# A change to a kernel

A Trainium2 kernel in raw Bass. Each change is traced through the code before it is run; then its result is given, and at the end why.

## The inputs

From the reference program:

~~~python
kernel_name = 'mk_sandwich_d1_jaxref_r8_4e9f6f'
~~~

The reference program's inputs, by name, type and shape:

~~~text
L0_attn_x: float32 [8, 256, 256]
L0_attn_w_down_q: float32 [192, 256]
L0_attn_b_down_q: float32 [192]
L0_attn_w_up_q: float32 [256, 192]
L0_attn_b_up_q: float32 [256]
L0_attn_w_down_kv: float32 [64, 256]
L0_attn_b_down_kv: float32 [64]
L0_attn_w_up_k: float32 [256, 64]
L0_attn_b_up_k: float32 [256]
L0_attn_w_up_v: float32 [256, 64]
L0_attn_b_up_v: float32 [256]
L0_attn_wq_r: float32 [256, 192]
L0_attn_bq_r: float32 [256]
L0_attn_wk_r: float32 [256, 64]
L0_attn_bk_r: float32 [256]
L0_attn_wo: float32 [256, 256]
L0_attn_bo: float32 [256]
L0_ffn_router_w: float32 [8, 256]
L0_ffn_gate_up_proj: float32 [8, 256, 1024]
L0_ffn_down_proj: float32 [8, 512, 256]
L0_ffn_shared_gate_w: float32 [256, 512]
L0_ffn_shared_up_w: float32 [256, 512]
L0_ffn_shared_down_w: float32 [512, 256]
~~~

## The kernel

This version passes the check below. Parts that the changes do not touch are left out, as marked.

~~~python
from contextlib import ExitStack
import numpy as np
import concourse.bass as bass
from concourse import mybir
F32 = mybir.dt.float32
BF16 = mybir.dt.bfloat16
I32 = mybir.dt.int32
ALU = mybir.AluOpType
ACT = mybir.ActivationFunctionType
AX = mybir.AxisListType
ds = bass.ds
P = 128
B, S, D = 8, 256, 256
NH, HD = 16, 16
DQ, DKV = 192, 64
E, I = 8, 512
NT = B * S // P
TB = S // P
KT = D // P
# ... lines 20 to 25 left out
NPART = 3
# ... lines 27 to 29 left out
K_SLOTS = (0, 0, 0, 1, 1, 2)
Q_SLOTS = (0, 1, 2, 0, 1, 0)
NSLOT = len(K_SLOTS)
ROWS = NSLOT * HD
MROWS = ROWS + NPART
HT = P // HD
WARM_ONES = 54
WLEN = KT * 2 * I + (I // P) * D
C_ID, C_TRI, C_ROPE, C_SEL = 0, 128, 256, 512
# ... lines 39 to 45 stand in the diff
    t = np.zeros((P, C_END), np.float32)
    t[:, C_ID:C_ID + P] = np.eye(P)
# ... lines 48 to 55 left out
    for top in SIDE.values():
        for f in range(ROT):
            t[top + f, C_ROPE:C_ROPE + S] = cos[:, f // 2]
# ... lines 59 to 70 stand in the diff
    x_tok = nc.dram_tensor("x_tok", [NT * P, D], F32, kind="Internal").ap()
    x_sc = nc.dram_tensor("x_sc", [NT * P, D], F32, kind="Internal").ap()
    y_exp = nc.dram_tensor("y_exp", [NR * P, D], F32, kind="Internal").ap()
    with ExitStack() as ctx:
        def sb(name, shape, dt=F32):
            return ctx.enter_context(nc.sbuf_tensor(name, shape, dt))
        def sem(name):
            return ctx.enter_context(nc.semaphore(name))
        wall = sb("wall", [P, E + 1, WLEN])
        x_sb = sb("x_sb", [P, NT, D])
        cst = sb("cst", [P, C_END])
        wd_sb = sb("wd_sb", [P, KT, D])
        wq_sb = sb("wq_sb", [P, KT, 2 * D])
        wkv_sb = sb("wkv_sb", [P, 3 * D])
        wrp_sb = sb("wrp_sb", [P, KT, P])
# ... lines 86 to 92 stand in the diff
        pv = sb("pv", [P, 4096])
        spare3 = wall[:, E - 3, :]
# ... lines 95 to 98 left out
        qf = spare[:, 0:512].rearrange("p (m c) -> p m c", m=2)
# ... lines 100 to 102 left out
        ctT = (spare[:, 2048:2560].rearrange("p (k c) -> p k c", k=KT),
# ... lines 104 to 111 left out
        parts = {"q": sb("parts_q", [P, NPART, 2, S], BF16), "k": sb("parts_k", [P, NPART, 2, S], BF16)}
        full = {"q": qf, "k": kf}
        nmax = sb("nmax", [P, 2, TB, NH // 2])
# ... lines 115 to 161 left out
        def xr(j, n=1):
            t = (spare if j < HOME else pv)[:, D * j:D * (j + n)]
# ... lines 164 to 169 stand in the diff
        cmp_h = flat_parts["k"].bitcast(F32)[:, 0:EARLY * (NT - 1)].rearrange("p (n k) -> p n k", n=EARLY)
        bank = [ctx.enter_context(nc.psum_tensor(f"bank{i}", [P, 512], F32)) for i in range(8)]
        st_bank, sm_bank, av_bank, w0, w1, w2 = bank[0:2], bank[2:4], bank[4], bank[5], bank[6], bank[7]
# ... lines 173 to 175 left out
            return (bank[6], bank[4])[n]
# ... lines 177 to 191 stand in the diff
            in_stats in_aggr in_var in_rstd at_stats at_aggr at_var at_rstd
# ... lines 193 to 197 left out
        sm = {n: sem(n) for n in names}
        def counted(value):
            return not isinstance(value, int) or value > 0
        block = ctx.enter_context(nc.Block())
        NLOAD = 3
        MOVED = {"A_R": 2, "A_T": 2, "A_Q": 3, "A_QK": 4, "M1": 4, "A_ev0": 6, "A_ev1": 6,
                 "A_khigh": 8, "A_qhigh": 8, "N_v": 9,
                 "M0": 12}
# ... lines 206 to 230 stand in the diff
            ahead = AHEAD[name.split("_")[0]]
# ... lines 232 to 242 stand in the diff
                steps[name](int(n), int(n) % 2)
        def run_slot(b, par, head, steps, order, last, behind):
# ... lines 245 to 263 left out
        def run_attention(eng, head, steps, order, last, behind=lambda *_: None):
# ... lines 265 to 271 stand in the diff
                run_slot(b, b % 2, head, steps, order, last, behind)
        def nothing(*_):
# ... lines 274 to 304 left out
        @block.sync
# ... lines 306 to 341 stand in the diff
            def xn2_store(b, par):
# ... lines 343 to 389 left out
            steps = {"A_stack": stack(0), "N_stack": stack(1), "E_store": xn2_store, "SM": nothing,
# ... lines 391 to 411 left out
        def _(pool):
            pool.memset(neg_half[:, :], -0.5).then_inc(sm["setup_pool"], 1)
            pool.memset(inv_e[:, :], float(np.exp(-1.0))).then_inc(sm["setup_pool"], 1)
            pool.wait_ge(sm["setup_pool"], 2)
            def power(name, count, out_ap, in_ap, n):
                if counted(count):
                    pool.wait_ge(sm[f"{name}_var"], count)
# ... lines 419 to 447 stand in the diff
                if counted(2 * b + half):
                    pool.wait_ge(sm["mT_ps"], 2 * b + half)
# ... lines 450 to 452 left out
                pool.tensor_tensor(res, src, mparts[:, :, 0, :], ALU.subtract).then_inc(sm["m_parts"], 1)
# ... lines 454 to 462 left out
            steps = {
# ... lines 464 to 466 left out
                "A_klow": lambda b, par: low("k", b), "A_qlow": lambda b, par: low("q", b),
# ... lines 468 to 477 stand in the diff
                     15: ("D_power2",)}
# ... lines 479 to 532 left out
            for c in (HALF - 2, HALF - 1):
# ... lines 534 to 547 stand in the diff
                                  .rearrange("p (n c) -> p n c", c=P),
                                  ones_bf[0:MROWS - ROWS, :].unsqueeze(1)
                                  .to_broadcast([MROWS - ROWS, NH * S // P, P])).then_inc(sm["ones_rows"], 16)
            def xnT_copy(b, par):
                act.wait_ge(sm["xnT_ps"], b + 1)
                act.activation(xnT, two(xnT_bank(b)), ACT.Copy).then_inc(sm["xnT_sb"], 1)
            def ct_copy(b, par):
# ... lines 555 to 557 left out
                if b == 0:
                    act.wait_ge(sm["wd_in"], 32)
                for m in range(2):
                    act.activation(ctT[par][:, m, :], two(ct_bank(b))[:, m, :], ACT.Identity, bias=bcol[:, m:m + 1]
                                   ).then_inc(sm["ct_sb"], 1)
            def qk_copy(m):
# ... lines 564 to 603 stand in the diff
                    act.wait_ge(sm["m_rows0"], 16 * (b + 1))
# ... lines 605 to 607 left out
# ... lines 608 to 614 stand in the diff
                if counted(2 * b):
# ... lines 616 to 624 left out
            def aT_copy(b, par):
# ... lines 626 to 629 left out
            def xn2T_copy(b, par):
# ... lines 631 to 633 left out
                act.activation(xn2T[:, :, :], two(router_bank(b)), ACT.Copy).then_inc(sm["xn2T_sb"], 1)
            steps = {
                "B_xnT": xnT_copy, "B_ct": ct_copy, "A_ev0": qk_copy(0), "A_ev1": qk_copy(1),
                "A_khigh": first_high, "A_qhigh": lambda b, par: high("q", b),
# ... lines 638 to 648 stand in the diff
            def xT_copy(seq, p):
                act.wait_ge(sm["xT_ps"], seq + 1)
                act.activation(xT[:, p, :], fx[:, 0:KT * P], ACT.Copy).then_inc(sm["xT_sb"], 1)
# ... lines 652 to 682 left out
        def _(dve):
# ... lines 684 to 696 stand in the diff
                    dve.memset(v_aug[:, p, :, :, HD:2 * HD], 1.0).then_inc(sm["setup_dve"], 1)
# ... lines 698 to 701 left out
                dve.sem_inc(sm["passed"], 1)
# ... lines 703 to 705 left out
            def a_stats(b, par):
# ... lines 707 to 716 left out
            def a_norm(b, par):
# ... lines 718 to 721 left out
                for t in range(TB):
                    dve.scalar_tensor_tensor(xn[:, t, :], tiles(t), mv["in"][:, t, 0:1],
                                             rstd["in"][:, t:t + 1].to_broadcast([P, D]),
                                             ALU.subtract, ALU.mult).then_inc(sm["xn_ready"], 1)
            def rope(b, par):
                dve.wait_ge(sm["r_ps"], b + 1)
                if counted(b):
# ... lines 729 to 747 stand in the diff
                    dve.wait_ge(sm["attn_w2"], 16 * 4)
                dve.wait_ge(sm["v_ps"], b + 1)
# ... lines 750 to 759 stand in the diff
                                  ALU.max, negate=True).then_inc(sm["sm_max"], 1)
            def divide(t):
                def f(b, par):
                    dve.wait_ge(sm["avT_ps"], 2 * b + t + 1)
                    o = w2[:, :].rearrange("p (h c) -> p h c", c=2 * HD)
                    dve.reciprocal(rec[:, :], o[:, :, HD]).then_inc(sm["rec_ready"], 1)
                    dve.wait_ge(sm["rec_ready"], 2 * b + t + 1)
                    if counted(b):
                        dve.wait_ge(sm["aT_ps"], b)
                    dve.tensor_tensor(a_sb[:, t, :].rearrange("p (h c) -> p h c", c=HD), o[:, :, 0:HD],
                                      rec[:, :].unsqueeze(2).to_broadcast([P, NH, HD]), ALU.mult
                                      ).then_inc(sm["a_ready"], 1)
# ... lines 772 to 794 left out
            def d_xn2(b, par):
# ... lines 796 to 801 left out
                for t in range(TB):
                    dve.scalar_tensor_tensor(xn2[:, t, :], tiles(t), mv2[:, TB * b + t, 0:1],
                                             rstd2[:, TB * b + t:TB * b + t + 1].to_broadcast([P, D]),
                                             ALU.subtract, ALU.mult).then_inc(sm["xn2_ready"], 1)
            def d_router(b, par):
                dve.wait_ge(sm["rt_ps"], b + 1)
                dve.tensor_copy(logits[:, ds(TB * b, TB), :],
# ... lines 809 to 816 stand in the diff
                     6: ("D_div0",), 8: ("D_div1", "B_norm",), 9: ("N_v",), 11: ("D_y",),
# ... lines 818 to 900 left out
            def way_back(n, par):
                chain(dve.scalar_tensor_tensor(base[:, :], base[:, :], float(P), low[:, :], ALU.mult, ALU.add))
# ... lines 903 to 910 stand in the diff
                dve.tensor_scalar(xr(j)[:, 0, :], x_sb[:, j, :], mv2[:, j, 0:1], gain[:, j:j + 1],
                                  ALU.subtract, ALU.mult).then_inc(sm["xr_ready"], 1)
# ... lines 913 to 957 left out
                dve.sem_inc(sm["passed"], 1)
# ... lines 959 to 961 left out
                dve.sem_inc(sm["passed"], 1)
# ... lines 963 to 971 left out
        def _(pe):
            ident = cst[:, C_ID:C_ID + P]
            def products(out_ap, pairs):
                for n, (lhsT, rhs) in enumerate(pairs):
                    last = pe.matmul(out_ap, lhsT, rhs, start=(n == 0), stop=(n == len(pairs) - 1))
                return last
            def turn(out_ap, in_ap):
                return pe.transpose(out_ap, in_ap, ident)
            def warm_bf(b, par):
# ... lines 981 to 999 stand in the diff
                        last = turn(two(xnT_bank(b))[:, k, P * t:P * t + P], xn[:, t, P * k:P * k + P])
                last.then_inc(sm["xnT_ps"], 1)
            def a_ct(b, par):
                if b == 0:
                    pe.wait_ge(sm["wd_in"], 32)
# ... lines 1005 to 1016 left out
            def a_rope(b, par):
                if b == 0:
                    pe.wait_ge(sm["attn_w"], 16 * NLOAD)
                if b == 1 or b == 2:
                    pe.wait_ge(sm["k_sb"], 2 * b)
                pe.wait_ge(sm["ct_sb"], 2 * b + 2)
                products(w0[:, 0:S], [(wrp_sb[:, k, :], ctT[par][:, k, :]) for k in range(KT)]
# ... lines 1024 to 1033 stand in the diff
                              start=(m == 0), stop=False, skip_group_check=True)
            def a_qk(b, par):
                pe.wait_ge(sm["rope_sb"], b + 1)
                qr, kr = slice(0, DKV), slice(DKV, P)
# ... lines 1038 to 1042 left out
                pe.matmul(two(w1)[:, 0, :], cst[qr, C_SEL:C_SEL + P], rope_t[qr, :],
# ... lines 1044 to 1070 stand in the diff
                    if b == B - 1:
                        pe.wait_ge(sm["k_sb"], 2 * B)
# ... lines 1073 to 1083 left out
            def quad(b, par, g):
                pe.wait_ge(sm["exp_done"], NH * b + QUAD * g + QUAD)
                if g % 2 == 0:
                    if counted(2 * b + g // 2):
# ... lines 1088 to 1093 stand in the diff
                                         v_aug[:, par, k, QUAD * g + c, :],
                                         probs[g % 2][:, c, S * k:S * k + S],
                                         start=(k == 0), stop=(k == TB - 1))
                last.then_inc(sm["av_done"], 1)
# ... lines 1098 to 1103 stand in the diff
                    pe.wait_ge(sm["m_rows1"], 16 * (b + 1))
                if counted(NH * b + h - 1):
# ... lines 1106 to 1113 stand in the diff
                    return
# ... lines 1115 to 1119 left out
                def f(b, par):
                    if t == 0:
                        pe.wait_ge(sm["o_copied"], 2 * b + 2)
                        if b == B - 2:
                            pe.wait_ge(sm["mT_sb"], 2 * B - 1)
                        elif b == B - 1:
                            pe.wait_ge(sm["y_ready"], b)
                        elif b >= 1:
                            pe.wait_ge(sm["logits_sb"], b)
                        else:
                            pe.wait_ge(sm["mT_sb"], 4)
                    else:
                        pe.wait_ge(sm["a_ready"], 2 * b + 1)
                    for g in range(4):
                        last = turn(w2[:, P * g:P * g + P], o_sb[:, g, P * t:P * t + P])
                    last.then_inc(sm["avT_ps"], 1)
# ... lines 1136 to 1163 left out
            def d_router(b, par):
                pe.wait_ge(sm["xn2T_sb"], b + 1)
                for t in range(TB):
# ... lines 1167 to 1173 stand in the diff
                     "M1": lambda b, par: m_turn(b, par, 1), "D_avT0": av_turn(0), "D_avT1": av_turn(1),
# ... lines 1175 to 1223 left out
            def gate_and_up(seq, p, kind):
                w, _ = gate_up_of(kind, seq)
# ... lines 1226 to 1237 left out
                def f(s, p):
                    if k == 0:
                        pe.wait_ge(sm["w_in"], 16 * (2 * (E - LATE) + 3))
                        pe.wait_ge(sm["xT_sb"], s + 1)
                        pe.wait_ge(sm["sm_max"], NH * B)
                    last = pe.matmul((fg, fu)[r][:, :], xT[:, p, P * k:P * k + P],
                                     wall[:, E, 2 * I * k + I * r:2 * I * k + I * r + I],
                                     start=(k == 0), stop=(k == KT - 1))
                    if k == KT - 1:
                        last.then_inc(sm[("g_ps", "u_ps")[r]], 1)
                return f
            def shared_half(r):
                def f(s, p):
                    pe.wait_ge(sm["xT_sb"], s + 1)
                    pe.wait_ge(sm[("sg_sb", "h_sb")[r]], s)
                    products((fg, fu)[r][:, :], [(xT[:, p, P * k:P * k + P],
                                                  wall[:, E, 2 * I * k + I * r:2 * I * k + I * r + I])
                                                 for k in range(KT)]).then_inc(sm[("g_ps", "u_ps")[r]], 1)
# ... lines 1256 to 1284 left out
            def body(seq, n, p, kinds):
# ... lines 1286 to 1291 left out
                _, w = gate_up_of(kind, seq)
# ... lines 1293 to 1301 left out
def kernel(**inputs):
# ... lines 1303 to 1318 left out
    wkv = np.concatenate([padded(head_minor(g["L0_attn_w_up_k"].T), P - DKV),
                          padded(head_minor(unturned(wk_r)), P - DKV),
                          padded(g["L0_attn_w_up_v"].T, P - DKV)], 1)
# ... lines 1322 to 1332 stand in the diff
        "x": g["L0_attn_x"].reshape(B * S, D),
# ... lines 1334 to 1355 left out
~~~

## The check

Each version is built for the chip and then run in the instruction-level simulator with its race detector on. The run must end, and the outputs must be finite and agree with the reference within bounds. A version can fail by a data race, a semaphore race, a deadlock, NaN or inf, wrong values, a read of memory that it has not written, or a refusal by the build. The simulator fills memory that was never written with NaN and refuses most reads of bytes that still belong to an earlier tile.

## Change 1, to the kernel above

~~~diff
--- before.py
+++ after.py
@@ -39,7 +39,8 @@
 C_DESC, C_TILE, C_LE, C_LT, C_ROW, C_NUM = 640, 648, 664, 728, 792, 793
 ROT = 10
 SIDE = {"q": 0, "k": DKV}
-C_END = C_NUM + P
+C_EVEN, C_ODD, C_SELH = C_NUM + P, C_NUM + P + 1, C_NUM + P + 2
+C_END = C_SELH + P
 def head_minor(a):
     return np.moveaxis(a.reshape(*a.shape[:-1], -1, HT, HD), -1, -2).reshape(a.shape)
 def constants():
@@ -59,12 +60,15 @@
             t[top + ROT + f, C_ROPE:C_ROPE + S] = sin[:, f // 2] * (1 if f % 2 else -1)
             for r in (f, ROT + f):
                 t[top + r, C_SEL + HT * f] = 1.0
+                t[top + r, C_SELH + f] = 1.0
     t[:, C_DESC:C_DESC + E] = E - np.arange(E)
     t[:, C_TILE:C_TILE + NT] = P * np.arange(NT)
     t[:, C_LE:C_LE + E * E] = (np.arange(E)[None, :] <= np.arange(E)[:, None]).reshape(-1)
     t[:, C_LT:C_LT + E * E] = (np.arange(E)[None, :] < np.arange(E)[:, None]).reshape(-1)
     t[:, C_ROW] = np.arange(P)
     t[:, C_NUM:C_NUM + P] = np.arange(P)
+    t[:, C_EVEN] = np.arange(P) // HD % 2 == 0
+    t[:, C_ODD] = np.arange(P) // HD % 2 == 1
     return t
 def program(nc, x, const, w_down, w_q, w_kv, w_rope, w_out, w_router, bias_col, bias_v, bias_o,
             gate_up, down, sh_gate, sh_up, sh_down, out):
@@ -86,7 +90,7 @@
         rope_t = sb("rope_t", [P, S])
         wo_sb = sb("wo_sb", [P, KT, D])
         wr_sb = sb("wr_sb", [P, KT, E])
-        bcol = sb("bcol", [P, 12])
+        bcol = sb("bcol", [P, 20])
         bv_sb = sb("bv_sb", [P, D])
         bo_sb = sb("bo_sb", [P, D])
         stacks = sb("stacks", [P, 2, 2, NH, S], BF16)
@@ -164,6 +168,14 @@
             return t.rearrange("p (n c) -> p n c", n=n)
         lows = [wq_sb[:, k, D * c:D * (c + 1)].bitcast(BF16).rearrange("p (n r) -> p n r", n=4)
                 for k in range(KT) for c in range(2)]
+        early = wall[:, E - 4, :]
+        qh, kh_even, kh_odd = (early[:, 512 * n:512 * n + 512].rearrange("p (m c) -> p m c", m=2) for n in range(3))
+        parts_1 = {k: early[:, 1536 + 768 * n:2304 + 768 * n].bitcast(BF16).rearrange("p (a m c) -> p a m c", a=NPART, m=2)
+                   for n, k in enumerate("qk")}
+        wq_h = wall[:, E - 5, 0:512].rearrange("p (k c) -> p k c", k=KT)
+        wk_h = wall[:, E - 5, 512:768]
+        def parts_of(k, b):
+            return parts_1[k] if b == 1 else parts[k]
         flat_parts = {k: parts[k][:, :, :, :].rearrange("p a b c -> p (a b c)") for k in "qk"}
         in_tile = flat_parts["q"][:, 0:NT * NR].rearrange("p (n t) -> p n t", n=NT)
         in_tile2 = flat_parts["q"][:, NT * NR:3 * NT * NR].rearrange("p (n a t) -> p n a t", n=NT, a=2)
@@ -177,15 +189,22 @@
         def two(t):
             return t[:, :].rearrange("p (a c) -> p a c", a=2)
         def xnT_bank(b):
-            return {1: st_bank[0], 2: av_bank}.get(b, w0)
+            return av_bank if b == 1 else w0
         def ct_bank(b):
-            return st_bank[1] if b == 1 else w1
+            return w2 if b == 1 else w1
+        def v_bank(b):
+            return st_bank[1] if b == 0 else w1
+        def first_bank(u):
+            return (sm_bank[0], sm_bank[1], av_bank)[u % 3]
+        def first_head(u):
+            half, n = u // 8, u % 8
+            return half, 2 * (n % 4) + n // 4
         def m_bank(b, half):
             return w0 if (b, half) == (B - 1, 1) else w2
         def router_bank(b):
             return w1 if b in (B - 3, B - 2) else w2
         names = """passed x0_in x1_in x2_in x_in wd_in attn_w attn_w2 const_in ones_rows
-            xn_ready xnT_ps xnT_sb ct_ps ct_sb r_ps rope_sb qk_ps k_sb q_sb v_ps v_ready kh qh k_res q_res km qm kl ql stacked0 stacked1
+            hw_sb hqk_ps hq_sb hk_sb xn_ready xnT_ps xnT_sb ct_ps ct_sb r_ps rope_sb qk_ps k_sb q_sb v_ps v_ready kh qh k_res q_res km qm kl ql stacked0 stacked1
             sm_ps sm_max m_parts mT_ps mT_sb m_rows0 m_rows1 st_ready exp_done av_done o_copied
             avT_ps rec_ready a_ready aT_ps aT_sb wo_ps y_ready yn_ready x1_ready xn2_ready xn2_out
             xn2T_ps xn2T_sb rt_ps logits_sb setup_pool setup_dve bias_sum id_ready
@@ -206,25 +225,31 @@
         AHEAD = {"B": 3, "A": 2, "N": 1, "M0": 1, "M1": 0, "C": 0, "D": -1, "E": -2}
         PROLOGUE = ((0, "O_rows W_ones B_stats B_power B_norm B_xnT"),
                     (1, "B_stats B_power B_norm"),
-                    (0, "B_ct A_ones A_R A_T A_Q A_QK"),
+                    (0, "A_ones B_ct"),
                     (1, "B_xnT"),
-                    (0, "A_ev0 F0_khigh F0_qhigh F0_kres F0_qres A_ev1 F0_kmid F0_qmid F0_klow F0_qlow"),
+                    (0, "H_w A_R A_T A_Q A_QK H_Q H_QK A_ev0 A_ev1 A_khigh A_qhigh H_q0 H_k0 A_kres A_kmid"),
                     (1, "B_ct"),
-                    (0, "F0_stack A_stack N_v W_stacks"),
-                    (2, "B_stats B_power B_norm"),
-                    (0, "F1_khigh F1_qhigh F1_kres S0 S1 F1_qres"),
-                    (1, "A_R A_T"),
-                    (0, "F1_kmid F1_qmid F1_klow"),
-                    (1, "A_Q"),
-                    (0, "S2 S3 F1_qlow N_stack"),
+                    (0, "A_qres A_qmid H_q1 A_klow A_qlow A_stack S0 S1 S2"),
+                    (1, "A_R"),
+                    (0, "S3"),
+                    (1, "A_T A_Q"),
+                    (0, "S4 H_k1 S5"),
                     (1, "A_QK"),
-                    (2, "B_xnT"),
-                    (0, "S4 S5 S6 S7 W_max M0 W_rows"),
-                    (1, "A_ev0 F0_khigh F0_qhigh F0_kres F0_qres A_ev1 F0_kmid F0_qmid F0_klow F0_qlow"),
-                    (1, "A_stack F1_khigh F1_qhigh F1_kres F1_qres"))
-        FIRST_ROW = {0: ((1, "F1_kmid F1_qmid F1_klow F1_qlow"), (2, "B_ct B_ct1"))}
-        def split_of(b, m=1):
-            return 2 * b + m + 1 if b < 2 else b + 3
+                    (0, "S6 S7 N_v S8 S9"),
+                    (1, "A_ev0 A_ev1"),
+                    (0, "S10 M0 S11"),
+                    (2, "B_stats B_power"),
+                    (1, "A_khigh A_qhigh A_kres A_qres A_kmid A_qmid A_klow A_qlow A_stack"),
+                    (0, "S12 S13"),
+                    (2, "B_norm B_xnT"),
+                    (0, "S14 S15"))
+        FIRST_ROW = {0: ((2, "B_ct B_ct1"),)}
+        def place(h):
+            return 2 * (h % HT) + h // HT
+        def half_of(t, m):
+            return t.rearrange("p (h m) c -> p h m c", m=2)[:, :, m, :]
+        def stacked_of(m, b):
+            return ("stacked0", b + 1) if m == 0 or b < 2 else ("stacked1", b - 1)
         def exists(b):
             return not isinstance(b, int) or 0 <= b < B
         def step_of(steps, name, b, par):
@@ -232,11 +257,11 @@
             if exists(b + ahead):
                 steps[name](b + ahead, (par + ahead) % 2)
         def units(b, h):
-            if not (isinstance(b, int) and b == 0):
+            if b:
                 return ((1, h),)
-            if h < 4:
-                return (0, 2 * h + 8), (0, 2 * h + 9)
-            return ((1, h - 4),) if h < 12 else ((1, 2 * h - 16), (1, 2 * h - 15))
+            if h < 6:
+                return ()
+            return ((1, 2 * h - 12), (1, 2 * h - 11)) if h < 12 else ((1, h),)
         def play(steps, text):
             for word in text.split():
                 name, n = word.split(":")
@@ -265,7 +290,7 @@
             for n, names in PROLOGUE:
                 for name in names.split():
                     if name[0] == "S":
-                        steps["SM"](0, 0, int(name[1]))
+                        steps["SM"](0, 0, int(name[1:]))
                     elif name in steps:
                         steps[name](n, n % 2)
             for b in range(B):
@@ -306,36 +331,42 @@
         def _(sp):
             x_t = x.rearrange("(n p) d -> p n d", p=P)
             sp.dma_start(x_sb[:, 0:TB, :], x_t[:, 0:TB, :]).then_inc(sm["x0_in"], 16)
-            sp.dma_start(cst[:, :], const).then_inc(sm["const_in"], 16)
-            sp.dma_start(wd_sb[:, :, :], w_down.rearrange("(k p) n -> p k n", p=P)).then_inc(sm["wd_in"], 16)
-            sp.dma_start(bcol[:, :], bias_col).then_inc(sm["wd_in"], 16)
+            sp.dma_start(cst[:, C_ID:C_ID + P], const[:, C_ID:C_ID + P]).then_inc(sm["const_in"], 16)
             sp.dma_start(x_sb[:, TB:2 * TB, :], x_t[:, TB:2 * TB, :]).then_inc(sm["x1_in"], 16)
-            sp.dma_start(wkv_sb[:, :], w_kv).then_inc(sm["attn_w"], 16)
-            sp.dma_start(wrp_sb[:, :, :], w_rope.rearrange("(k p) n -> p k n", p=P)).then_inc(sm["attn_w"], 16)
-            sp.dma_start(wq_sb[:, :, :], w_q.rearrange("(k p) n -> p k n", p=P)).then_inc(sm["attn_w"], 16)
+            sp.dma_start(cst[:, C_ID + P:C_END], const[:, C_ID + P:C_END]).then_inc(sm["const_in"], 16)
             sp.dma_start(x_sb[:, 2 * TB:3 * TB, :], x_t[:, 2 * TB:3 * TB, :]).then_inc(sm["x2_in"], 16)
             sp.dma_start(bv_sb[:, :], bias_v.partition_broadcast(P)[:, 0, :]).then_inc(sm["attn_w2"], 16)
             sp.dma_start(bo_sb[:, :], bias_o.partition_broadcast(P)[:, 0, :]).then_inc(sm["attn_w2"], 16)
             sp.dma_start(wo_sb[:, :, :], w_out.rearrange("(k p) n -> p k n", p=P)).then_inc(sm["attn_w2"], 16)
             sp.dma_start(wr_sb[:, :, :], w_router.rearrange("(k p) n -> p k n", p=P)).then_inc(sm["attn_w2"], 16)
             sp.dma_start(x_sb[:, 3 * TB:NT, :], x_t[:, 3 * TB:NT, :]).then_inc(sm["x_in"], 16)
+            def whole(b):
+                for part in range(NPART):
+                    for side, key, slots, sems in ((1, "k", K_SLOTS, ("kh", "km", "kl")),
+                                                   (0, "q", Q_SLOTS, ("qh", "qm", "ql"))):
+                        sp.wait_ge(sm[sems[part]], b + 1)
+                        for r, slot in enumerate(slots):
+                            if slot == part:
+                                sp.dma_start(
+                                    stacks[HD * r:HD * r + HD, b, side, :, :].rearrange("d h c -> d (h c)"),
+                                    parts_of(key, b)[:, part, :, :],
+                                ).then_inc(sm["stacked0"], 16)
             def stack(m):
                 def f(b, par):
-                    before = NH * (b - 2) + 8 * (m + 1)
-                    if counted(before):
-                        sp.wait_ge(sm["st_ready"], before)
-                        sp.sem_inc(sm["passed"], 1)
-                    first = b == 0 and m == 0
+                    if b < 2:
+                        if m == 0:
+                            whole(b)
+                        return
+                    sp.wait_ge(sm["st_ready"], NH * (b - 2) + 8 * (m + 1))
+                    sp.sem_inc(sm["passed"], 1)
                     for side, key, slots, sems in ((1, "k", K_SLOTS, ("kh", "km", "kl")),
                                                    (0, "q", Q_SLOTS, ("qh", "qm", "ql"))):
                         for part in range(NPART):
-                            if first and key == "q" and part < 2:
-                                continue
-                            sp.wait_ge(sm[sems[part]], split_of(b, m))
+                            sp.wait_ge(sm[sems[part]], b + 1)
                             for r, slot in enumerate(slots):
                                 if slot == part:
                                     sp.dma_start(
-                                        stacks[HD * r:HD * r + HD, par, side, 8 * m:8 * m + 8, :],
+                                        half_of(stacks[HD * r:HD * r + HD, b % 2, side, :, :], m),
                                         parts[key][:, part, m, :],
                                     ).then_inc(sm[f"stacked{m}"], 16)
                 return f
@@ -419,29 +450,13 @@
                 pool.tensor_tensor(out_ap, in_ap, neg_half[:, 0:1].to_broadcast([P, n]), ALU.pow
                                    ).then_inc(sm[f"{name}_rstd"], 1)
             def residual(k, b):
-                pool.wait_ge(sm[f"{k}h"], split_of(b))
-                pool.tensor_tensor(full[k], full[k], parts[k][:, 0, :, :], ALU.subtract
+                pool.wait_ge(sm[f"{k}h"], b + 1)
+                pool.tensor_tensor(full[k], full[k], parts_of(k, b)[:, 0, :, :], ALU.subtract
                                    ).then_inc(sm[f"{k}_res"], 1)
             def low(k, b):
-                pool.wait_ge(sm[f"{k}m"], split_of(b))
-                pool.tensor_tensor(parts[k][:, 2, :, :], full[k], parts[k][:, 1, :, :], ALU.subtract
+                pool.wait_ge(sm[f"{k}m"], b + 1)
+                pool.tensor_tensor(parts_of(k, b)[:, 2, :, :], full[k], parts_of(k, b)[:, 1, :, :], ALU.subtract
                                    ).then_inc(sm[f"{k}l"], 1)
-            def half_residual(k, m):
-                def f(b, par):
-                    if k == "q" and b == 0:
-                        return
-                    pool.wait_ge(sm[f"{k}h"], split_of(b, m))
-                    pool.tensor_tensor(full[k][:, m, :], full[k][:, m, :], parts[k][:, 0, m, :], ALU.subtract
-                                       ).then_inc(sm[f"{k}_res"], 1)
-                return f
-            def half_low(k, m):
-                def f(b, par):
-                    if k == "q" and b == 0:
-                        return
-                    pool.wait_ge(sm[f"{k}m"], split_of(b, m))
-                    pool.tensor_tensor(parts[k][:, 2, m, :], full[k][:, m, :], parts[k][:, 1, m, :], ALU.subtract
-                                       ).then_inc(sm[f"{k}l"], 1)
-                return f
             def m_split(b, par, half):
                 n = 8 * b + 4 * half
                 pool.wait_ge(sm["sm_max"], NH * b + 8 * (half + 1))
@@ -468,10 +483,6 @@
                 "D_power": lambda b, par: power("at", b + 1, rstd["at"][:, :], var["at"][:, :], TB),
                 "D_x1": add_x,
                 "D_power2": lambda b, par: power("ff", b + 1, rstd2[:, ds(TB * b, TB)], var["ff"][:, :], TB),
-                "F0_kres": half_residual("k", 0), "F0_qres": half_residual("q", 0),
-                "F1_kres": half_residual("k", 1), "F1_qres": half_residual("q", 1),
-                "F0_klow": half_low("k", 0), "F0_qlow": half_low("q", 0),
-                "F1_klow": half_low("k", 1), "F1_qlow": half_low("q", 1),
                 "SM": nothing}
             order = {0: ("M1",), 6: ("B_power",), 8: ("A_kres", "M0",),
                      9: ("A_qres",), 10: ("A_klow",), 11: ("A_qlow",), 12: ("D_power",), 13: ("D_x1",),
@@ -534,14 +545,29 @@
                 plus_x(c, c % 2)
         @block.scalar
         def _(act):
-            def first_stack(b, par):
-                for part, name in ((0, "qh"), (1, "qm")):
-                    act.wait_ge(sm[name], 1)
-                    for r, slot in enumerate(Q_SLOTS):
-                        if slot == part:
-                            act.dma_start(stacks[HD * r:HD * r + HD, 0, 0, 0:8, :], parts["q"][:, part, 0, :]
-                                          ).then_inc(sm["stacked0"], 16)
+            def first_loads():
+                act.dma_start(wd_sb[:, :, :], w_down.rearrange("(k p) n -> p k n", p=P)).then_inc(sm["wd_in"], 16)
+                act.dma_start(bcol[:, :], bias_col).then_inc(sm["wd_in"], 16)
+                act.dma_start(wrp_sb[:, :, :], w_rope.rearrange("(k p) n -> p k n", p=P)).then_inc(sm["attn_w"], 16)
+                act.dma_start(wq_sb[:, :, :], w_q.rearrange("(k p) n -> p k n", p=P)).then_inc(sm["attn_w"], 16)
+                act.dma_start(wkv_sb[:, :], w_kv).then_inc(sm["attn_w"], 16)
+            def first_w(b, par):
+                act.wait_ge(sm["bias_sum"], 2)
+                for k in range(KT):
+                    act.activation(wq_h[:, k, :].rearrange("p (m h d) -> p m h d", m=2, h=HT),
+                                   wq_sb[:, k, 0:D].rearrange("p (m d h) -> p m h d", m=2, h=HT), ACT.Copy
+                                   ).then_inc(sm["hw_sb"], 1)
+                act.activation(wk_h.rearrange("p (m h d) -> p m h d", m=2, h=HT),
+                               wkv_sb[:, 0:D].rearrange("p (m d h) -> p m h d", m=2, h=HT), ACT.Copy
+                               ).then_inc(sm["hw_sb"], 1)
+            def first_q(m):
+                def f(b, par):
+                    act.wait_ge(sm["hqk_ps"], 1)
+                    act.activation(qh[:, m, :], two(st_bank[1])[:, m, :], ACT.Identity, bias=bcol[:, 12 + m:13 + m]
+                                   ).then_inc(sm["hq_sb"], 1)
+                return f
             def ones_rows(b, par):
+                first_loads()
                 act.wait_ge(sm["setup_dve"], 1)
                 for p in range(2):
                     act.dma_start(stacks[ROWS:MROWS, p, 1, :, :].rearrange("p h c -> p (h c)")
@@ -564,40 +590,30 @@
                 def f(b, par):
                     if m == 0:
                         if b == 0:
-                            act.wait_ge(sm["bias_sum"], 1)
+                            act.wait_ge(sm["bias_sum"], 2)
                         act.wait_ge(sm["qk_ps"], b + 1)
                         if counted(b):
-                            act.wait_ge(sm["kl"], split_of(b - 1))
-                            act.wait_ge(sm["ql"], split_of(b - 1))
+                            act.wait_ge(sm["kl"], b)
+                            act.wait_ge(sm["ql"], b)
                     act.activation(kf[:, m, :], two(w0)[:, m, :], ACT.Identity, bias=bcol[:, 4 + m:5 + m]
                                    ).then_inc(sm["k_sb"], 1)
                     act.activation(qf[:, m, :], two(w1)[:, m, :], ACT.Identity, bias=bcol[:, 2 + m:3 + m]
                                    ).then_inc(sm["q_sb"], 1)
                 return f
             def first_high(b, par):
-                if counted(16 * 2 * NSLOT * b):
-                    act.wait_ge(sm["stacked0"], 16 * 2 * NSLOT * b)
-                if counted(16 * 2 * NSLOT * b):
-                    act.wait_ge(sm["stacked1"], 16 * 2 * NSLOT * b)
+                if b == 2:
+                    act.wait_ge(sm["stacked0"], 16 * 2 * NSLOT)
+                elif b > 2:
+                    for m in range(2):
+                        name, count = stacked_of(m, b - 1)
+                        act.wait_ge(sm[name], 16 * 2 * NSLOT * count)
                 high("k", b)
             def high(k, b):
                 act.wait_ge(sm[f"{k}_sb"], 2 * b + 2)
-                act.activation(parts[k][:, 0, :, :], full[k], ACT.Copy).then_inc(sm[f"{k}h"], 1)
+                act.activation(parts_of(k, b)[:, 0, :, :], full[k], ACT.Copy).then_inc(sm[f"{k}h"], 1)
             def mid(k, b):
-                act.wait_ge(sm[f"{k}_res"], split_of(b))
-                act.activation(parts[k][:, 1, :, :], full[k], ACT.Copy).then_inc(sm[f"{k}m"], 1)
-            def half_high(k, m):
-                def f(b, par):
-                    act.wait_ge(sm[f"{k}_sb"], 2 * b + m + 1)
-                    if b == 1:
-                        act.wait_ge(sm[f"stacked{m}"], 16 * 2 * NSLOT)
-                    act.activation(parts[k][:, 0, m, :], full[k][:, m, :], ACT.Copy).then_inc(sm[f"{k}h"], 1)
-                return f
-            def half_mid(k, m):
-                def f(b, par):
-                    act.wait_ge(sm[f"{k}_res"], split_of(b, m))
-                    act.activation(parts[k][:, 1, m, :], full[k][:, m, :], ACT.Copy).then_inc(sm[f"{k}m"], 1)
-                return f
+                act.wait_ge(sm[f"{k}_res"], b + 1)
+                act.activation(parts_of(k, b)[:, 1, :, :], full[k], ACT.Copy).then_inc(sm[f"{k}m"], 1)
             def mT_out(b, par, half):
                 act.wait_ge(sm["mT_ps"], 2 * b + half + 1)
                 if half:
@@ -608,7 +624,7 @@
                 act.activation(mT[:, :], m_bank(b, half)[:, 0:P].bitcast(BF16)[0:NPART * NH // 2, :], ACT.Copy
                                ).then_inc(sm["mT_sb"], 1)
                 act.wait_ge(sm["mT_sb"], 2 * b + half + 1)
-                act.dma_start(stacks[ROWS:MROWS, par, 0, 8 * half:8 * half + 8, :],
+                act.dma_start(half_of(stacks[ROWS:MROWS, par, 0, :, :], half),
                               mT[:, :]).then_inc(sm[f"m_rows{half}"], 16)
             def o_copy(b, half):
                 act.wait_ge(sm["av_done"], NQ * b + 2 * half + 2)
@@ -638,11 +654,8 @@
                 "A_kmid": lambda b, par: mid("k", b), "A_qmid": lambda b, par: mid("q", b),
                 "M0": lambda b, par: mT_out(b, par, 0), "M1": lambda b, par: mT_out(b, par, 1),
                 "C_o0": lambda b, par: o_copy(b, 0), "D_o1": lambda b, par: o_copy(b, 1),
-                "D_aT": aT_copy, "E_xn2T": xn2T_copy, "SM": nothing, "O_rows": ones_rows, "F0_stack": first_stack,
-                "F0_khigh": half_high("k", 0), "F0_qhigh": half_high("q", 0),
-                "F1_khigh": half_high("k", 1), "F1_qhigh": half_high("q", 1),
-                "F0_kmid": half_mid("k", 0), "F0_qmid": half_mid("q", 0),
-                "F1_kmid": half_mid("k", 1), "F1_qmid": half_mid("q", 1)}
+                "D_aT": aT_copy, "E_xn2T": xn2T_copy, "SM": nothing, "O_rows": ones_rows,
+                "H_w": first_w, "H_q0": first_q(0), "H_q1": first_q(1)}
             order = {2: ("M1",), 3: ("E_xn2T",), 4: ("D_o1",),
                      5: ("A_ev0",), 6: ("A_ev1",), 7: ("A_khigh",), 8: ("A_qhigh",), 9: ("D_aT", "A_kmid",), 10: ("B_xnT", "A_qmid",),
                      12: ("C_o0",), 13: ("M0",), 14: ("B_ct",)}
@@ -684,13 +697,16 @@
             def ones_and_sums(b, par):
                 dve.wait_ge(sm["attn_w"], 16 * NLOAD)
                 dve.wait_ge(sm["wd_in"], 32)
-                dve.wait_ge(sm["const_in"], 16)
+                dve.wait_ge(sm["const_in"], 32)
                 dve.tensor_copy(idb[:, :], cst[:, C_ID:C_ID + P]).then_inc(sm["setup_dve"], 1)
                 dve.tensor_copy(tri_bf[:, :], cst[:, C_TRI:C_TRI + P]).then_inc(sm["setup_dve"], 1)
                 dve.tensor_tensor(wkv_sb[:, 0:D], wkv_sb[:, 0:D], wkv_sb[:, D:2 * D], ALU.add)
                 dve.tensor_tensor(wq_sb[:, :, 0:D], wq_sb[:, :, 0:D], wq_sb[:, :, D:2 * D], ALU.add)
+                dve.tensor_tensor(bcol[:, 12:16], bcol[:, 12:16], bcol[:, 16:20], ALU.add
+                                  ).then_inc(sm["bias_sum"], 1)
                 dve.tensor_tensor(bcol[:, 2:6], bcol[:, 2:6], bcol[:, 6:10], ALU.add
                                   ).then_inc(sm["bias_sum"], 1)
+                dve.wait_ge(sm["bias_sum"], 2)
             def ones(b, par):
                 dve.memset(ones_bf[:, :], 1.0).then_inc(sm["setup_dve"], 1)
                 for p in range(2):
@@ -729,19 +745,13 @@
                     dve.wait_ge(sm["qk_ps"], b)
                 dve.scalar_tensor_tensor(rope_t[:, :], w0[:, 0:S], bcol[:, 10:11], cst[:, C_ROPE:C_ROPE + S],
                                          ALU.add, ALU.mult).then_inc(sm["rope_sb"], 1)
-            def first_residual(m):
+            def first_k(m):
                 def f(b, par):
-                    if b == 0:
-                        dve.wait_ge(sm["qh"], split_of(b, m))
-                        dve.tensor_tensor(qf[:, m, :], qf[:, m, :], parts["q"][:, 0, m, :], ALU.subtract
-                                          ).then_inc(sm["q_res"], 1)
-                return f
-            def first_low(m):
-                def f(b, par):
-                    if b == 0:
-                        dve.wait_ge(sm["qm"], split_of(b, m))
-                        dve.tensor_tensor(parts["q"][:, 2, m, :], qf[:, m, :], parts["q"][:, 1, m, :], ALU.subtract
-                                          ).then_inc(sm["ql"], 1)
+                    dve.wait_ge(sm["hqk_ps"], 1)
+                    for dst, col in ((kh_even, C_EVEN), (kh_odd, C_ODD)):
+                        dve.scalar_tensor_tensor(dst[:, m, :], two(st_bank[0])[:, m, :], bcol[:, 14 + m:15 + m],
+                                                 cst[:, col:col + 1].to_broadcast([P, S]), ALU.add, ALU.mult
+                                                 ).then_inc(sm["hk_sb"], 1)
                 return f
             def v_add(b, par):
                 if isinstance(b, int) and b == 0:
@@ -750,10 +760,16 @@
                 if b >= 2:
                     dve.wait_ge(sm["av_done"], NQ * (b - 1))
                 dve.tensor_tensor(v_aug[:, par, :, :, 0:HD],
-                                  two(w1).rearrange("p t (h d) -> p t h d", d=HD),
+                                  two(v_bank(b)).rearrange("p t (h d) -> p t h d", d=HD),
                                   bv_sb[:, :].rearrange("p (h d) -> p h d", d=HD).unsqueeze(1)
                                   .to_broadcast([P, TB, NH, HD]), ALU.add).then_inc(sm["v_ready"], 1)
             def sm_max(b, par, u):
+                if b == 0:
+                    half, h = first_head(u)
+                    dve.wait_ge(sm["sm_ps"], u + 1)
+                    dve.tensor_reduce(nmax[:, half, :, h], two(first_bank(u)), AX.X, ALU.max, negate=True
+                                      ).then_inc(sm["sm_max"], 1)
+                    return
                 half, qt, pair = u // 8, (u // 4) % 2, u % 4
                 dve.wait_ge(sm["sm_ps"], NH * b + u + 1)
                 dve.tensor_reduce(nmax[:, half, qt, 2 * pair:2 * pair + 2], two(sm_bank[u % 2]), AX.X,
@@ -809,8 +825,7 @@
                                 router_bank(b)[:, 0:TB * E].rearrange("p (t e) -> p t e", e=E)).then_inc(sm["logits_sb"], 1)
             steps = {
                 "O_rows": ones, "A_ones": ones_and_sums, "A_T": rope,
-                "F0_qres": first_residual(0), "F1_qres": first_residual(1),
-                "F0_qlow": first_low(0), "F1_qlow": first_low(1), "B_stats": a_stats, "B_norm": a_norm, "N_v": v_add, "SM": sm_max,
+                "H_k0": first_k(0), "H_k1": first_k(1), "B_stats": a_stats, "B_norm": a_norm, "N_v": v_add, "SM": sm_max,
                 "D_div0": divide(0), "D_div1": divide(1), "D_y": d_wo, "D_yn": d_yn, "D_stats": d_stats,
                 "E_xn2": d_xn2, "E_router": d_router}
             order = {0: ("E_xn2",), 1: ("A_T",), 5: ("E_router", "B_stats",),
@@ -903,8 +918,8 @@
                 dve.tensor_copy(back_i[:, :], base[:, :]).then_inc(sm["back_ready"], 1)
             def scaled(j, par):
                 if j == 0:
-                    dve.wait_ge(sm["kl"], split_of(B - 1))
-                    dve.wait_ge(sm["ql"], split_of(B - 1))
+                    dve.wait_ge(sm["kl"], B)
+                    dve.wait_ge(sm["ql"], B)
                     dve.wait_ge(sm["v_ps"], B)
                 if j == HOME:
                     dve.wait_ge(sm["av_done"], NQ * B)
@@ -981,19 +996,11 @@
                 pe.wait_ge(sm["setup_dve"], 1)
                 for _ in range(WARM_ONES):
                     pe.matmul(w2[:, 0:P], ones_bf[:, :], ones_bf[:, :], start=True, stop=True)
-            def warm(n, to):
-                def f(b, par):
-                    if to is av_bank:
-                        pe.wait_ge(sm["xnT_sb"], 3)
-                    for _ in range(n):
-                        pe.matmul(to[:, :], ident, x_sb[:, 0:TB, :].rearrange("p t c -> p (t c)"),
-                                  start=True, stop=True)
-                return f
             def a_xnT(b, par):
                 if isinstance(b, int) and b == 0:
                     pe.wait_ge(sm["const_in"], 16)
                 pe.wait_ge(sm["xn_ready"], TB * (b + 1))
-                if b >= 3:
+                if b >= 2:
                     pe.wait_ge(sm["k_sb"], 2 * b)
                 for k in range(KT):
                     for t in range(TB):
@@ -1024,10 +1031,8 @@
                          ).then_inc(sm["r_ps"], 1)
             def a_q(b, par):
                 if b == 0:
-                    pe.wait_ge(sm["bias_sum"], 1)
-                if b == 1:
-                    pe.wait_ge(sm["v_ready"], 1)
-                if b == 2:
+                    pe.wait_ge(sm["bias_sum"], 2)
+                if b == 1 or b == 2:
                     pe.wait_ge(sm["q_sb"], 2 * b)
                 for m in range(2):
                     pe.matmul(two(w1)[:, m, :], wq_sb[:, 0, P * m:P * m + P], ctT[par][:, 0, :],
@@ -1044,27 +1049,63 @@
                           start=False, stop=True, skip_group_check=True)
                 pe.matmul(two(w0)[:, 0, :], cst[kr, C_SEL:C_SEL + P], rope_t[kr, :],
                           start=False, stop=True, skip_group_check=True).then_inc(sm["qk_ps"], 1)
+            def first_qk_a(b, par):
+                pe.wait_ge(sm["hw_sb"], 3)
+                for m in range(2):
+                    pe.matmul(two(st_bank[1])[:, m, :], wq_h[:, 0, P * m:P * m + P], ctT[par][:, 0, :],
+                              start=(m == 0), stop=False, skip_group_check=True)
+            def first_qk_b(b, par):
+                qr, kr = slice(0, DKV), slice(DKV, P)
+                for m in range(2):
+                    pe.matmul(two(st_bank[1])[:, m, :], wq_h[qr, 1, P * m:P * m + P], ctT[par][qr, 1, :],
+                              start=False, stop=(m == 1), skip_group_check=True)
+                    pe.matmul(two(st_bank[0])[:, m, :], wk_h[kr, P * m:P * m + P], ctT[par][kr, 1, :],
+                              start=(m == 0), stop=(m == 1), skip_group_check=True)
+                pe.matmul(two(st_bank[1])[:, 0, :], cst[qr, C_SELH:C_SELH + P], rope_t[qr, :],
+                          start=False, stop=True, skip_group_check=True)
+                pe.matmul(two(st_bank[0])[:, 0, :], cst[kr, C_SELH:C_SELH + P], rope_t[kr, :],
+                          start=False, stop=True, skip_group_check=True).then_inc(sm["hqk_ps"], 1)
             def a_v(b, par):
-                before = 1 if b == 0 else min(b + 2, B)
-                pe.wait_ge(sm["q_sb"], 2 * before)
+                if b == 0:
+                    pe.wait_ge(sm["hq_sb"], 2)
+                else:
+                    pe.wait_ge(sm["q_sb"], 2 * min(b + 2, B))
                 for t in range(TB):
-                    last = products(two(w1)[:, t, :], [(ctT[par][:, 1, P * t:P * t + P], wkv_sb[:, 2 * D:3 * D])])
+                    last = products(two(v_bank(b))[:, t, :], [(ctT[par][:, 1, P * t:P * t + P], wkv_sb[:, 2 * D:3 * D])])
                 last.then_inc(sm["v_ps"], 1)
+            def first_scores(u):
+                half, h = first_head(u)
+                rows = slice(32 * (h // 2), 32 * (h // 2) + 32)
+                if u == 2:
+                    pe.wait_ge(sm["xnT_sb"], 2)
+                if u % 8 == 0:
+                    pe.wait_ge(sm["hq_sb"], half + 1)
+                if u % 4 == 0:
+                    pe.wait_ge(sm["hk_sb"], 2 * half + h % 2 + 1)
+                if u >= 3:
+                    pe.wait_ge(sm["sm_max"], u - 2)
+                for t in range(TB):
+                    last = pe.matmul(two(first_bank(u))[:, t, :], qh[rows, half, P * t:P * t + P],
+                                     (kh_even, kh_odd)[h % 2][rows, half, :], start=True, stop=True)
+                last.then_inc(sm["sm_ps"], 1)
             def sm_scores(b, par, u):
+                if b == 0:
+                    return first_scores(u)
                 half, qt, pair = u // 8, (u // 4) % 2, u % 4
                 if u % 8 == 0:
-                    pe.wait_ge(sm[f"stacked{half}"], 16 * 2 * NSLOT * (b + 1))
-                if counted(NH * b + u - 1):
-                    pe.wait_ge(sm["sm_max"], NH * b + u - 1)
+                    name, count = stacked_of(half, b)
+                    pe.wait_ge(sm[name], 16 * 2 * NSLOT * count)
+                pe.wait_ge(sm["sm_max"], NH if (b, u) == (1, 0) else NH * b + u - 1)
                 for c in range(2):
                     h = 8 * half + 2 * pair + c
                     last = pe.matmul(two(sm_bank[u % 2])[:, c, :],
-                                     stacks[0:ROWS, par, 0, h, P * qt:P * qt + P],
-                                     stacks[0:ROWS, par, 1, h, :], start=True, stop=True)
+                                     stacks[0:ROWS, par, 0, place(h), P * qt:P * qt + P],
+                                     stacks[0:ROWS, par, 1, place(h), :], start=True, stop=True)
                 last.then_inc(sm["sm_ps"], 1)
             def m_turn(b, par, half):
                 if isinstance(b, int) and b == 0 and half == 0:
                     pe.wait_ge(sm["setup_dve"], 5)
+                    pe.wait_ge(sm["ct_sb"], 4)
                 pe.wait_ge(sm["m_parts"], 8 * b + 4 * half + 4)
                 if half:
                     pe.wait_ge(sm["mT_sb"], 2 * b + 1)
@@ -1088,6 +1129,8 @@
                         pe.wait_ge(sm["o_copied"], 2 * b + g // 2)
                 if g == 0:
                     pe.wait_ge(sm["v_ready"], b + 1)
+                    if b == 0:
+                        pe.wait_ge(sm["sm_max"], NH - 1)
                 for k in range(TB):
                     for c in range(QUAD):
                         last = pe.matmul(two(av_bank)[32 * c:32 * c + 32, g % 2, :],
@@ -1098,6 +1141,10 @@
             def head(b, par, h):
                 if h == 0 and isinstance(b, int) and b < 2:
                     pe.wait_ge(sm["ones_rows"], 32)
+                if b == 0 and h < 2:
+                    pe.wait_ge(*((sm["hk_sb"], 4), (sm["v_ready"], 1))[h])
+                if b == 0 and h == 0:
+                    pe.wait_ge(sm["stacked0"], 16 * 2 * NSLOT)
                 if h == 0:
                     pe.wait_ge(sm["m_rows0"], 16 * (b + 1))
                 if h == 8:
@@ -1106,8 +1153,8 @@
                     pe.wait_ge(sm["exp_done"], NH * b + h - 1)
                 for k in range(TB):
                     last = pe.matmul(two(st_bank[h % 2])[:, k, :],
-                                     stacks[0:MROWS, par, 1, h, P * k:P * k + P],
-                                     stacks[0:MROWS, par, 0, h, :], start=True, stop=True)
+                                     stacks[0:MROWS, par, 1, place(h), P * k:P * k + P],
+                                     stacks[0:MROWS, par, 0, place(h), :], start=True, stop=True)
                 last.then_inc(sm["st_ready"], 1)
             def behind(b, par, h):
                 if h % QUAD < QUAD - 1:
@@ -1167,7 +1214,7 @@
                     last = products(router_bank(b)[:, E * t:E * t + E], [(xn2T[:, k, P * t:P * t + P], wr_sb[:, k, :])
                                                              for k in range(KT)])
                 last.then_inc(sm["rt_ps"], 1)
-            steps = {"W_ones": warm_bf, "W_stacks": warm(7, w2), "W_max": warm(2, w2), "W_rows": warm(3, av_bank),
+            steps = {"W_ones": warm_bf, "H_Q": first_qk_a, "H_QK": first_qk_b,
                      "B_xnT": a_xnT, "B_ct": a_ct, "B_ct1": lambda b, par: ct_half(b, 1), "A_R": a_rope, "A_Q": a_q,
                      "A_QK": a_qk, "N_v": a_v,
                      "SM": sm_scores, "M0": lambda b, par: m_turn(b, par, 0),
@@ -1322,11 +1369,12 @@
     wrp = np.zeros((D, P), f)
     wrp[0:DQ, SIDE["q"]:SIDE["q"] + 2 * ROT] = turned(wq_r)
     wrp[DQ:D, SIDE["k"]:SIDE["k"] + 2 * ROT] = turned(wk_r)
-    col = np.zeros((P, 12), f)
+    col = np.zeros((P, 20), f)
     col[:, 0:2] = np.concatenate([g["L0_attn_b_down_q"], g["L0_attn_b_down_kv"]]).reshape(2, P).T
     for c, v in ((2, g["L0_attn_b_up_q"]), (4, g["L0_attn_b_up_k"]),
                  (6, unturned(g["L0_attn_bq_r"])), (8, unturned(g["L0_attn_bk_r"]))):
         col[:, c:c + 2] = head_minor(v).reshape(2, P).T
+        col[:, c + 10:c + 12] = np.asarray(v, f).reshape(2, P).T
     col[SIDE["q"]:SIDE["q"] + 2 * ROT, 10] = turned(g["L0_attn_bq_r"])
     col[SIDE["k"]:SIDE["k"] + 2 * ROT, 10] = turned(g["L0_attn_bk_r"])
     arrays = {
~~~

### Trace

1. Hunks in order.
   - Constants: C_EVEN, C_ODD and C_SELH are added, and `cst` grows by 130 columns. `bcol` goes from 12 to 20 columns.
   - Scratch: `early = wall[:, E - 4, :]` holds qh, kh_even, kh_odd and parts_1. `wall[:, E - 5, 0:768]` holds wq_h and wk_h.
   - Banks: xnT of 1 moves to av_bank, ct of 1 to w2, v of 0 to st_bank[1]. The 16 score units of b=0 rotate over sm_bank[0], sm_bank[1] and av_bank.
   - New semaphores are hw_sb, hqk_ps, hq_sb and hk_sb. Prologue, `place`, `stacked_of` and `units` change.
   - SP: the constant load becomes two DMAs on const_in. Weight loads move to ACT. `whole(b)` sends b<2 on stacked0.
   - Pool, ACT and DVE: half-splits are removed, and first_w, first_q and first_k are added.
   - PE: first_qk_a/b, first_scores and new waits are added. Host: columns 12 to 19 are filled.

2. Constants and columns. C_SELH = 793+128+2 = 923 and C_END = 1051. The parity vectors are written at 921 and 922, outside C_NUM (793 to 920). Host `c + 10` for c = 2, 4, 6, 8 gives 12, 14, 16, 18, each two wide, and DVE adds 16:20 into 12:16. first_q reads 12+m and first_k reads 14+m, which match q and k.

3. Scratch sizes. early: three times 512 = 1536 floats. Each parts_1 is 768 floats = 1536 bf16 = 3·2·256, ending at 3072 = WLEN. The fit is exact. Whether an expert weight load into slots 3 and 4 is held back depends on LATE and the load lines, which are left out; no finding is built on them.

4. bias_sum. Two increments come from DVE, and ACT (first_w, qk_copy) and PE (a_q) wait for 2. The wq and wkv adds precede these on DVE. All printed waits use the full total, so this count is consistent.

5. First product. first_w gives 2+1 increments of hw_sb, and PE waits for 3. first_qk_b follows A_QK(0) on PE, which waited rope_sb 1. Could DVE rewrite rope_t for b=1 while H_QK reads it? `rope` only waits qk_ps 1, but H_k0 stands before A_T(1) on DVE and waits hqk_ps 1, which PE raises on the last reader. Closed.

6. Score banks for b=0. u=2 uses av_bank and waits xnT_sb 2, so the xnT(1) reader is done. u=3 waits sm_max 1, u=15 waits sm_max 13, each the reader of unit u-3. (1,0) goes to sm_bank[0], last used by u=15, and waits NH = 16. quad(0,0) waits sm_max 15, covering u=14 on av_bank. Heads 8 to 15: first_head(8) = (1, 0), hq_sb 2 and hk_sb 3; u=12 gives h=1 and hk_sb 4. Row starts are 0, 32, 64 and 96.

7. st_bank and w banks. a_v(0) writes st_bank[1] after hq_sb 2. head(0,0) takes st_bank[0] after hk_sb 4, and head(0,1) takes st_bank[1] after v_ready 1. a_q(1) waits q_sb 2 for w1, and xnT(2) waits k_sb 4 for w0. m_turn(0,0) waits ct_sb 4 before w2. Every new bank reuse has its reader waited for.

8. Units for b=0 in the loop: h=6 gives 0, 1; h=11 gives 10, 11; h=12 to 15 give 12 to 15. All 16 appear once, and with S0 to S15 in the prologue no count is missed.

9. const_in. SP issues `cst[:, C_ID:C_ID + P]` with const_in +16, then x1, then `cst[:, C_ID + P:C_END]` with const_in +16, and no wait stands between them. PE's first transpose has `pe.wait_ge(sm["const_in"], 16)`, while DVE waits 32. Which increments can make 16? The Trainium skill's DMA page says a DMA's 16 comes from up to 16 engines finishing independently, and that a wait for 16 may pass on a later DMA's early completions when two in flight share one semaphore. Here both DMAs are in flight on SP, so 16 can be eight from each, with part of the identity still missing. Does anything else order PE's read of the identity? `xn_ready` comes from DVE's a_norm(0); in the prologue that runs before A_ones, where DVE waits const_in 32. W_ones waits setup_dve 1, from `ones`. Neither carries the identity load. The old code had one DMA and 16 was the full total. This stays open as a fault.

10. stacked0. whole(0) sends 6 slots × 2 sides = 12 DMAs, 192 in all; whole(1) adds 192 to the same semaphore. head(0,0) waits `16 * 2 * NSLOT` = 192. Is whole(1) held until whole(0) has landed? It waits only kh, qh, km and so on at 2. ACT's high("k",1) waits k_sb 4, and first_high has a wait only for `b == 2` and `b > 2`. The removed half_high had `if b == 1: act.wait_ge(sm[f"stacked{m}"], 16 * 2 * NSLOT)`. ev0(1) waits kl and ql at 1, which order the production of the low parts, not their DMAs' completion. So increments of b=1 can help meet 192 for b=0.

11. stacked_of afterwards: b=2, m=0 expects 576 on stacked0, which is 192+192+192; m=1 expects 192 on stacked1. The totals are right, so no deadlock comes from them.

12. Other checks. half_of takes heads m, m+2, and so on; place(h) = 2(h%8)+h//8 addresses the same layout, and `whole` flattens (h, m) from parts (m, c) with partition row order (d, h); head_minor puts h innermost, so each partition's two halves become adjacent heads 2h and 2h+1, agreeing with place.

13. Weighing. Bank reuse and counts hold. Two partial waits share a semaphore with later unordered DMAs: const_in at 16, met first, and stacked0 at 192. Both are ambiguous whatever the timing, unless completions on one queue are credited in issue order, which the skill denies. The hidden weight loads into slots 3 and 4 remain a lesser risk. The forecast is a semaphore race, first at PE's const_in wait.

Verdict before the run: it fails with a semaphore race (chance of passing: 27 in 100).

### Result

The version failed with a semaphore race.

~~~text
SemaphoreRace: PE (I-3142) waits for semaphore $108 const_in >= 16, which can be met by SP (I-53) (incremented it to 16) and also by SP (I-55) (incremented it to 32): on hardware the wait may pass after either.
~~~

## Trying a fix

Step 9 found this fault: SP's I-53 and I-55 are the two unordered constant loads, and PE's I-3142 waits for const_in 16 of 32. The second load needs its own semaphore. Step 10's stacked0 slip needs `whole(1)` held until `whole(0)` has landed at 192.

~~~diff
--- before.py
+++ after.py
@@ -204,5 +204,5 @@
         def router_bank(b):
             return w1 if b in (B - 3, B - 2) else w2
-        names = """passed x0_in x1_in x2_in x_in wd_in attn_w attn_w2 const_in ones_rows
+        names = """passed x0_in x1_in x2_in x_in wd_in attn_w attn_w2 const_in const2_in ones_rows
             hw_sb hqk_ps hq_sb hk_sb xn_ready xnT_ps xnT_sb ct_ps ct_sb r_ps rope_sb qk_ps k_sb q_sb v_ps v_ready kh qh k_res q_res km qm kl ql stacked0 stacked1
             sm_ps sm_max m_parts mT_ps mT_sb m_rows0 m_rows1 st_ready exp_done av_done o_copied
@@ -334,5 +334,5 @@
             sp.dma_start(cst[:, C_ID:C_ID + P], const[:, C_ID:C_ID + P]).then_inc(sm["const_in"], 16)
             sp.dma_start(x_sb[:, TB:2 * TB, :], x_t[:, TB:2 * TB, :]).then_inc(sm["x1_in"], 16)
-            sp.dma_start(cst[:, C_ID + P:C_END], const[:, C_ID + P:C_END]).then_inc(sm["const_in"], 16)
+            sp.dma_start(cst[:, C_ID + P:C_END], const[:, C_ID + P:C_END]).then_inc(sm["const2_in"], 16)
             sp.dma_start(x_sb[:, 2 * TB:3 * TB, :], x_t[:, 2 * TB:3 * TB, :]).then_inc(sm["x2_in"], 16)
             sp.dma_start(bv_sb[:, :], bias_v.partition_broadcast(P)[:, 0, :]).then_inc(sm["attn_w2"], 16)
@@ -356,4 +356,6 @@
                     if b < 2:
                         if m == 0:
+                            if b == 1:
+                                sp.wait_ge(sm["stacked0"], 16 * 2 * NSLOT)
                             whole(b)
                         return
@@ -698,5 +700,6 @@
                 dve.wait_ge(sm["attn_w"], 16 * NLOAD)
                 dve.wait_ge(sm["wd_in"], 32)
-                dve.wait_ge(sm["const_in"], 32)
+                dve.wait_ge(sm["const_in"], 16)
+                dve.wait_ge(sm["const2_in"], 16)
                 dve.tensor_copy(idb[:, :], cst[:, C_ID:C_ID + P]).then_inc(sm["setup_dve"], 1)
                 dve.tensor_copy(tri_bf[:, :], cst[:, C_TRI:C_TRI + P]).then_inc(sm["setup_dve"], 1)
~~~

Each constant load now has its own full count of 16, and DVE still waits for both. On stacked0 every increment of b=1 follows the 192 that PE and ACT count; SP waits only for its own earlier DMAs, so no cycle arises. The totals 384 and 576 stay. The remaining risks are a left-out wait on const_in, the order of b=2's stacked0 increments, and the left-out expert loads into the scratch slots. Chance of passing: 77 in 100.

The patched version passed the check.

The run confirms that the `const_in` race is gone and that no other fault shows in the simulator; the patched version was not run on a chip. The patch cures that race. The wait for `stacked0` 192 was not tested alone, so the run does not prove it needed. It gives up the overlap of `whole(1)` with the landing of `whole(0)`; a semaphore for each b would keep that overlap.

## Why change 1 failed

A wait for at least a count names a DMA only if no other increment can stand in for that DMA's own. The Trainium skill's DMA page gives the ground: a DMA's 16 comes from up to 16 engines that finish independently. Before change 1, one DMA loaded `cst`, so 16 was the full count. By the skill page a chip could be harmed too: PE may read identity columns that have not landed. No chip run shows it.

The trace in hindsight. Step 9 decided it.

Step 12 is false in "each partition's two halves become adjacent heads 2h and 2h+1": 2h and 2h+1 are slots. By `place(h) = 2 * (h % HT) + h // HT` they hold heads h and h+8. Its "half_of takes heads m, m+2" likewise names slots; half m holds heads 8m to 8m+7.

Step 5 is false in "`rope` only waits qk_ps 1": `rope` also waits for `r_ps` at `b + 1`, and for b=1 PE raises that after H_QK. Its conclusion stands.

Step 10's fault follows from the code, but no message shows it. The patched version lacks it: SP waits for 192 before `whole(1)`, so the increments of b=1 are ordered after those that the wait in `head` counts.

Step 3 left the weight loads into slots 3 and 4 open on left-out lines; the patched version keeps that placement, and the simulator accepted it.

To carry over. When one DMA is split into several that keep the same semaphore, check every wait on it. A wait for less than the total is safe if every increment that it does not count is ordered after the wait, or after all the increments that it counts.
